# A change to a kernel

A Trainium2 kernel in raw Bass for eight cores. Each change is traced through the code before it is run; then its result is given, and at the end why.

## The inputs

From the reference program:

~~~python
kernel_name = 'mk_conv_seq_d1_conv_nchw192_8aa788'
_drawn_inputs = setup_inputs
def setup_inputs(seed: int = 0):
    np.random.seed(seed)
    _w = jnp.asarray
    def _rec_inputs():
        import jax
        import jax.numpy as jnp
        _gk = jax.random.key(seed)
        x = -0.0001538 + 1 * jax.random.normal(jax.random.fold_in(_gk, 1), (8, 192, 64, 64), jnp.float32)
        return x
    x = _rec_inputs()
    def _L0_conv_setup():
        import jax, jax.numpy as jnp
        import numpy as np
        LATENT = 96
        RDK = LATENT ** 0.5
        key = jax.random.key(seed)
        k1, k2, k3, k4, k5 = jax.random.split(key, 5)
        B, C, H, W = (8, 192, 64, 64)
        x = jax.random.normal(k1, (B, C, H, W), dtype=jnp.float32)
        Wt = jax.random.normal(k2, (3 * LATENT, C), dtype=jnp.float32) * 0.05
        bt = jax.random.normal(k3, (3 * LATENT,), dtype=jnp.float32) * 0.05
        Wd = jax.random.normal(k4, (C, LATENT), dtype=jnp.float32) * 0.05
        bd = jax.random.normal(k5, (C,), dtype=jnp.float32) * 0.05
        return {'x': x, 'Wt': Wt, 'bt': bt, 'Wd': Wd, 'bd': bd}
    _L0_conv_all = _L0_conv_setup()
    _L0_conv_in = {k: v for k, v in _L0_conv_all.items() if k in ('Wt', 'bt', 'Wd', 'bd', )}
    del _L0_conv_all
    return {
        "x": x,
        "L0_conv_Wt": _L0_conv_in["Wt"],
        "L0_conv_bt": _L0_conv_in["bt"],
        "L0_conv_Wd": _L0_conv_in["Wd"],
        "L0_conv_bd": _L0_conv_in["bd"],
    }
def setup_inputs(seed=0):
    import zlib
    import numpy as np
    out = dict(_drawn_inputs(seed))
    spreads = {}
    factors = {'L0_conv_Wt': 4.226}
    for name, (base, spread) in spreads.items():
        noise = np.random.default_rng([zlib.crc32(name.encode()), seed]).standard_normal(out[name].shape)
        drawn = base * np.exp(spread * noise) if base else spread * noise
        out[name] = jnp.asarray(drawn.astype(out[name].dtype))
    for name, factor in factors.items():
        out[name] = (out[name] * factor).astype(out[name].dtype)
    return out
~~~

## The kernel

This version passes the check below. Parts that the changes do not touch are left out, as marked.

~~~python
from contextlib import ExitStack
import numpy as np
import concourse.bass as bass
import concourse.mybir as mybir
from concourse.bass_utils import run_bass_kernel_spmd
F32 = mybir.dt.float32
F32R = mybir.dt.float32r
F16 = mybir.dt.float16
I32 = mybir.dt.int32
ALU = mybir.AluOpType
ACT = mybir.ActivationFunctionType
AX = mybir.AxisListType
P = 128
CHUNK = 512
def attention_conv_kernel(nc, x, x_parts, w_parts, wd, identity, out):
    C, N = x.shape
    L = wd.shape[0] - 1
    W3 = 3 * L
    R = C - P
    BIAS_LO = R + 32
    RB = BIAS_LO + 1
    HALVES = 2
    CH = C // HALVES
    CHUNKS = N // CHUNK
    QT = N // P
    KT = CHUNK // P
    MAXES = KT * CHUNKS
    V2 = 2 * L + 1
    ACC_STRIDE = CHUNK // 2
    HALF = CHUNK // 2
    END_ORDER = (1, 0)
    SCALE = float(L) ** -0.5
    P_SCALE_LOG = 10
    P_SHIFT = P_SCALE_LOG * float(np.log(2.0))
    QK_TOP_LOG = 11
    V_TOP_LOG = 14
    ROW_LOG = 15
    LS = L + 2
    LEAST = 2.0 ** -40
    EXPONENT_BITS = 0x7F800000
    KINDS = "qvk"
    S_RING = 3
    M_RING = 2
    P_RING = 5
    LAG = 2
    FIRST_QB = 2
    PASSES = [(0, 0, KT * FIRST_QB), (0, KT * FIRST_QB, QT)] + [(c, 0, QT) for c in range(1, CHUNKS)]
    LAST_PASS = len(PASSES) - 1
    BASE = [sum(end - first for _, first, end in PASSES[:p]) for p in range(len(PASSES) + 1)]
    TILES = BASE[-1]
    MAX_BASE = [b for b in BASE]
    PASS_OF = [p for p, (_, first, end) in enumerate(PASSES) for _ in range(first, end)]
    QK = [(name[0], int(name[1:])) for name in "k0 q0 q1 q2 q3 q4 q5 q6 q7 k1 k2 k3 k4 k5 k6 k7".split()]
    FROM_PSUM = 3
    TILE_BANK = {"k0": "s0", "q0": "s1", "q1": "s2", "q2": "a0", "q3": "a1", "q4": "a0", "q5": "a1", "q6": "a0",
                 "q7": "a1"}
    Y_USES = [(name[0], int(name[1:])) for name in "v0 v1 k1 k2 k3 k4 v2 v3 f0 v4 v5 v6 v7 k5 k6 k7".split()]
    Y_AT = {(0, 0): ("k", 2), (0, 2): ("k", 3), (0, 4): ("k", 4), (0, 6): ("v", 2),
            (1, 1): ("v", 3), (1, 5): ("v", 4), (1, 9): ("v", 5), (1, 13): ("v", 6), (1, 17): ("v", 7),
            (1, 21): ("k", 5), (2, 5): ("k", 6), (2, 10): ("k", 7)}
    WD_AT = (1, 19)
    FACTOR_AT = (1, 3)
    EARLY_MAXES = 4
    MAX_AT = []
    for p in range(LAST_PASS):
        pairs = (BASE[p + 1] - BASE[p]) // 2
        first, end = (0, pairs - 1) if p == 0 else (1, pairs - 2)
        start = EARLY_MAXES if p == 0 else 0
        due = BASE[p + 2] - BASE[p + 1] - start
        MAX_AT.append({2 * (first + i): range(start + i * due // (end - first), start + (i + 1) * due // (end - first))
                       for i in range(end - first)})
    JOIN_AT = [2 * (BASE[1] - BASE[0]) // 2 - 1] + [BASE[p + 1] - BASE[p] - 4 for p in range(1, LAST_PASS)]
    def maxima_at(p, r):
        due = MAX_AT[p].get(r - r % 2, ()) if p < LAST_PASS else ()
        return due[r % 2:r % 2 + 1], due[2:] if r % 2 else ()
    TURN_AT = [QT - 8] * LAST_PASS + [6]
    PROJECT_AT = [[QT - 5, QT - 1]] * LAST_PASS + [[10, 13]]
    y_view = out.rearrange("(h c) n -> c h n", h=HALVES)
    x_view = x.rearrange("(h c) n -> c h n", h=HALVES)
    ctx = ExitStack()
    with ctx:
        def sb(name, shape, dt=F32):
            return ctx.enter_context(nc.sbuf_tensor(name, shape, dt))
        def bank(name):
            return ctx.enter_context(nc.psum_tensor(name, [P, CHUNK], F32))
        def sem(name):
            return ctx.enter_context(nc.semaphore(name))
        x_stage = sb("x_stage", [P, CHUNKS, 2, CHUNK])
        x_hi = sb("x_hi", [P, CHUNKS, 2, CHUNK], F32R)
        x_lo = sb("x_lo", [P, CHUNKS, 2, CHUNK], F32R)
        w_in = sb("w_in", [P, 3, W3])
        wd_in = sb("wd_in", [L + 1, C])
        wa_hi = sb("wa_hi", [P, W3], F32R)
        wa_lo = sb("wa_lo", [P, W3], F32R)
        wb_mix = sb("wb_mix", [P, W3], F32R)
        wb_bias = sb("wb_bias", [RB, W3], F32R)
        wd_hi = sb("wd_hi", [L + 1, C], F32R)
        wd_lo = sb("wd_lo", [L + 1, C], F32R)
        ident = sb("ident", [P, P])
# ... lines 100 to 106 left out
        stat_diag = sb("stat_diag", [P, 7])
        stat_all = sb("stat_all", [P, 7])
        bound = sb("bound", [P, 3])
        inverse_bound = sb("inverse_bound", [P, 3])
        to_half = sb("to_half", [P, 3])
        v_power = sb("v_power", [P, 1])
        s_scale = sb("s_scale", [P, 1])
        q_hi = sb("q_hi", [LS, N], F16)
        q_lo = sb("q_lo", [L, N], F16)
        k_hi = sb("k_hi", [LS, N + CHUNK], F16)
        k_lo = sb("k_lo", [L, N], F16)
        v_all = sb("v_all", [L, N])
        v_ops = sb("v_ops", [P, QT, V2 + 1], F16)
        v_copied = sb("v_copied", [P, KT, L])
        copied = sb("copied", [L, 3, CHUNK])
        part_max = sb("part_max", [P, KT, CHUNKS])
        neg_max = sb("neg_max", [P, KT])
        max_rows = sb("max_rows", [P, 2, KT], F16)
        minus_row = sb("minus_row", [LS, 1], F16)
        first_factor = sb("first_factor", [P, KT])
        acc_first = sb("acc_first", [P, KT, V2])
        p_hi = sb("p_hi", [P, P_RING, CHUNK], F16)
        p_lo = sb("p_lo", [P, P_RING, CHUNK], F16)
        acc_sb = sb("acc_sb", [P, KT, V2])
        inverse = sb("inverse", [P, KT])
        att = sb("att", [P, KT, L + 1])
        att_hi = sb("att_hi", [L + 1, CHUNK], F32R)
        att_lo = sb("att_lo", [L + 1, CHUNK], F32R)
        y_sb = sb("y_sb", [CH, HALVES, CHUNK])
        wa_in, wb_in, bias_in = (w_in[:, i, :] for i in range(3))
        s_bank = [bank(f"s_bank{i}") for i in range(S_RING)]
        acc_bank = [bank(f"acc_bank{i}") for i in range(2)]
        y_bank = bank("y_bank")
        m_bank = [bank(f"m_bank{i}") for i in range(M_RING)]
        by_name = {"s0": s_bank[0], "s1": s_bank[1], "s2": s_bank[2], "a0": acc_bank[0], "a1": acc_bank[1]}
        end_s_bank = m_bank
        end_turn_bank = [y_bank, m_bank[0]]
        end_y_bank = [s_bank[0:2], [s_bank[2], m_bank[1]]]
        wa_landed = sem("wa_landed")
        wb_landed = sem("wb_landed")
        bias_landed = sem("bias_landed")
        wd_landed = sem("wd_landed")
        ident_in = sem("ident_in")
        bias_rows = sem("bias_rows")
        x_ones_set = sem("x_ones_set")
        columns_set = sem("columns_set")
        w_hi_done = sem("w_hi_done")
# ... lines 154 to 168 left out
        tile_lo_done = sem("tile_lo_done")
        tile_copied = sem("tile_copied")
        copy_lo_done = sem("copy_lo_done")
        v_turned = sem("v_turned")
        v_hi_done = sem("v_hi_done")
        v_copy_done = sem("v_copy_done")
        v_lo_done = sem("v_lo_done")
        wd_scaled = sem("wd_scaled")
        wd_hi_done = sem("wd_hi_done")
        wd_done = sem("wd_done")
        max_made = sem("max_made")
        max_taken = sem("max_taken")
        max_joined = sem("max_joined")
        max_rows_done = sem("max_rows_done")
        max_row_in = sem("max_row_in")
        keys_again = sem("keys_again")
        factor_made = sem("factor_made")
        factor_done = sem("factor_done")
        first_joined = sem("first_joined")
        first_added = sem("first_added")
        s_made = sem("s_made")
        p_done = sem("p_done")
        p_lo_done = sem("p_lo_done")
        pv_done = sem("pv_done")
        acc_out = [sem("acc_out0"), sem("acc_out1")]
        inverse_done = sem("inverse_done")
        acc_joined = sem("acc_joined")
        att_done = sem("att_done")
        att_turned = sem("att_turned")
        att_hi_done = sem("att_hi_done")
        att_lo_done = sem("att_lo_done")
        y_made = sem("y_made")
        x_res_in = sem("x_res_in")
        y_done = sem("y_done")
        y_out = sem("y_out")
        end_s_made = sem("end_s_made")
        end_p_done = sem("end_p_done")
        end_p_lo_done = sem("end_p_lo_done")
        end_pv_done = sem("end_pv_done")
        end_inverse_done = sem("end_inverse_done")
        end_scaled = sem("end_scaled")
        end_scaled_2 = sem("end_scaled_2")
        end_joined = sem("end_joined")
        end_turned = sem("end_turned")
        end_hi_done = sem("end_hi_done")
        end_lo_done = sem("end_lo_done")
        end_made = sem("end_made")
        end_done = sem("end_done")
        HALVES_KNOWN = 7
        S_SCALE_KNOWN = 8
        V_POWER_KNOWN = 9
        def half_cols(a):
            return slice(a * HALF, (a + 1) * HALF)
        def end_sums(s, c0, c1):
            return acc_bank[s // 2][:, (s % 2) * ACC_STRIDE + c0:(s % 2) * ACC_STRIDE + c1]
        def cols(j):
            return slice(j * CHUNK, (j + 1) * CHUNK)
        def pass_cols(p):
            return cols(p)
        def max_cols(p):
            return cols(0 if p <= 1 else p)
        def tile_bank(kind, i):
            name = f"{kind}{i}"
            return by_name[TILE_BANK[name]] if name in TILE_BANK else y_bank
        def wait_qk(eng, kind, i):
            u = QK.index((kind, i))
            if u < FROM_PSUM:
                eng.wait_ge(tile_lo_done, u + 1)
            else:
                eng.wait_ge(copy_lo_done, u - FROM_PSUM + 1)
        def wait_y_free(eng, kind, i):
            at = Y_USES.index((kind, i))
            if at == 0:
                eng.wait_ge(scale_step, 3)
            elif Y_USES[at - 1][0] == "v":
                eng.wait_ge(v_copy_done, Y_USES[at - 1][1] + 1)
            elif Y_USES[at - 1][0] == "f":
                eng.wait_ge(factor_done, 1)
            else:
                eng.wait_ge(tile_copied, QK.index(Y_USES[at - 1]) - FROM_PSUM + 1)
        block = ctx.enter_context(nc.Block())
        @block.sync
        def _(sp):
            def load_x(j):
                for part in range(2):
                    sp.dma_start(x_stage[:, j, part, :], x_parts[:, part, cols(j)]).then_inc(x_in[part][j], 16)
            def move_max_rows(p):
                sp.wait_ge(max_rows_done, 2 * p + 2)
                for r in range(2):
                    row = k_hi[L + r:L + r + 1, pass_cols(p)].rearrange("o (p t) -> o p t", t=KT)
                    sp.dma_start(row, max_rows[:, r, :]).then_inc(max_row_in, 16)
            def load_x_res(c):
                if c >= 1:
                    sp.wait_ge(y_out, 16 * HALVES * c)
                sp.dma_start(y_sb[:, :, :], x_view[:, :, cols(c)]).then_inc(x_res_in, 16)
            def store_y(c):
                for h in range(HALVES):
                    sp.wait_ge(y_done, HALVES * c + h + 1)
                    sp.dma_start(y_view[:, h, cols(c)], y_sb[:, h, :]).then_inc(y_out, 16)
# ... lines 268 to 284 left out
            for n, a in enumerate(END_ORDER):
                for h in range(HALVES):
                    sp.wait_ge(end_done, HALVES * n + h + 1)
                    at = slice((CHUNKS - 1) * CHUNK + a * HALF, (CHUNKS - 1) * CHUNK + (a + 1) * HALF)
                    sp.dma_start(y_view[:, h, at], y_sb[:, h, half_cols(a)]).then_inc(y_out, 16)
            sp.wait_ge(y_out, 16 * HALVES * (CHUNKS + 1))
        @block.gpsimd
        def _(pool):
            nc.gpsimd.memset(ones[:, :], 1.0).then_inc(columns_set, 1)
            nc.gpsimd.memset(stats[:, :], 0.0).then_inc(columns_set, 1)
            pool.wait_ge(columns_set, 2)
            nc.gpsimd.memset(x_lo[R:RB, :, 1, :].bitcast(F32), 1.0).then_inc(x_ones_set, 1)
            for j in range(CHUNKS):
                pool.wait_ge(x_hi_done, 2 * j + 1)
                if j == 0:
                    pool.wait_ge(x_ones_set, 1)
                nc.gpsimd.tensor_tensor(x_lo[:, j, 0, :], x_stage[:, j, 0, :], x_hi[:, j, 0, :], ALU.subtract)\
                    .then_inc(xa_lo_done, 1)
            pool.wait_ge(xa_lo_done, CHUNKS)
            nc.gpsimd.memset(v_ops[:, :, L:L + 1], 1.0).then_inc(columns_set, 1)
            pool.wait_ge(columns_set, 3)
            nc.gpsimd.memset(q_hi[L:LS, :], 2.0 ** ROW_LOG).then_inc(columns_set, 1)
            pool.wait_ge(columns_set, 4)
            nc.gpsimd.memset(minus_row[L:LS, :], -2.0 ** ROW_LOG).then_inc(columns_set, 1)
            pool.wait_ge(columns_set, 5)
            def copy_lo(u):
                kind, i = QK[u]
                n = u - FROM_PSUM
                hi, lo = (q_hi, q_lo) if kind == "q" else (k_hi, k_lo)
                at = max_cols(i + 1) if kind == "k" else cols(i)
                pool.wait_ge(tile_copied, n + 1)
                nc.gpsimd.tensor_tensor(lo[:, cols(i)], copied[:, n % 3, :], hi[0:L, at], ALU.subtract)\
                    .then_inc(copy_lo_done, 1)
            def copied_v_lo(i):
                tiles = slice(i * KT, (i + 1) * KT)
                pool.wait_ge(v_copy_done, i + 1)
                nc.gpsimd.tensor_tensor(v_ops[:, tiles, L + 1:V2], v_copied[:, :, :], v_ops[:, tiles, 0:L],
                                        ALU.subtract).then_inc(v_lo_done, 1)
            copied_v_lo(0)
            for u in range(FROM_PSUM, QK.index(("q", 6))):
                copy_lo(u)
            copied_v_lo(1)
            for u in range(QK.index(("q", 6)), QK.index(("k", 1))):
                copy_lo(u)
            for kind, i in Y_USES[2:Y_USES.index(("v", 7))]:
                if kind == "f":
                    continue
                if kind == "v":
                    copied_v_lo(i)
                else:
                    copy_lo(QK.index((kind, i)))
                if (kind, i) == ("v", 2):
                    for half in range(2):
                        pool.wait_ge(acc_out[half], 1)
                    nc.gpsimd.tensor_tensor(acc_first[:, :, 0:L], acc_first[:, :, 0:L], acc_first[:, :, L + 1:V2],
                                            ALU.add).then_inc(first_joined, 1)
                    pool.wait_ge(wd_landed, 16)
                    pool.wait_ge(scale_step, V_POWER_KNOWN)
                    nc.gpsimd.tensor_tensor(wd_in[0:L, :], wd_in[0:L, :], v_power[0:L, :].broadcast_to([L, C]),
                                            ALU.mult).then_inc(wd_scaled, 1)
                if (kind, i) == ("v", 5):
                    pool.wait_ge(first_joined, 1)
                    pool.wait_ge(factor_done, 1)
                    nc.gpsimd.tensor_tensor(acc_first[:, :, 0:L + 1], acc_first[:, :, 0:L + 1],
                                            first_factor[:, :].unsqueeze(2).broadcast_to([P, KT, L + 1]), ALU.mult)\
                        .then_inc(first_joined, 1)
            copied_v_lo(CHUNKS - 1)
            pool.wait_ge(wd_scaled, 1)
            pool.wait_ge(wd_hi_done, 1)
            nc.gpsimd.tensor_tensor(wd_lo[:, :], wd_in[:, :], wd_hi[:, :], ALU.subtract).then_inc(wd_done, 1)
            copy_lo(QK.index(("k", 5)))
            for c in range(CHUNKS - 1):
                if c == 1:
                    copy_lo(QK.index(("k", 6)))
                    copy_lo(QK.index(("k", 7)))
                for half in range(2):
                    pool.wait_ge(acc_out[half], c + 2)
                nc.gpsimd.tensor_tensor(acc_sb[:, :, 0:L], acc_sb[:, :, 0:L], acc_sb[:, :, L + 1:V2], ALU.add)\
                    .then_inc(acc_joined, 1)
                pool.wait_ge(acc_joined, c + 1)
                if c == 0:
                    pool.wait_ge(first_joined, 2)
                    nc.gpsimd.tensor_tensor(acc_sb[:, :, 0:L + 1], acc_sb[:, :, 0:L + 1], acc_first[:, :, 0:L + 1],
                                            ALU.add).then_inc(first_added, 1)
                    pool.wait_ge(first_added, 1)
                pool.wait_ge(inverse_done, c + 1)
                if c >= 1:
                    pool.wait_ge(att_turned, c)
                nc.gpsimd.tensor_tensor(att[:, :, :], acc_sb[:, :, 0:L + 1],
                                        inverse[:, :].unsqueeze(2).broadcast_to([P, KT, L + 1]), ALU.mult)\
                    .then_inc(att_done, 1)
        @block.tensor
        def _(pe):
            def max_product(p, n):
                number = MAX_BASE[p] + n
                kt, qb = n % KT, PASSES[p][1] // KT + n // KT
                if p <= 1 and kt == 0:
                    pe.wait_ge(tile_hi_done, QK.index(("q", qb)) + 1)
                if p >= 2 and n == 0:
                    pe.wait_ge(tile_hi_done, QK.index(("k", p - 1)) + 1)
                if number < M_RING:
                    pe.wait_ge(v_out, CHUNKS - M_RING + number + 1)
# ... lines 387 to 391 left out
            def make_tile(kind, i):
                s = slice(KINDS.index(kind) * L, (KINDS.index(kind) + 1) * L)
                first = (kind, i) == ("v", 0)
                if kind == "v":
# ... lines 396 to 398 left out
                else:
                    o = tile_bank(kind, i)[0:L, :]
                    if kind == "k" and i >= 1:
                        wait_y_free(pe, kind, i)
                    elif kind == "q" and i >= 4:
                        pe.wait_ge(tile_copied, QK.index(("q", i - 2)) - FROM_PSUM + 1)
                if first:
                    pe.wait_ge(w_hi_done, 1)
# ... lines 407 to 423 left out
            def turn_stats():
                pe.wait_ge(ident_in, 16)
                pe.wait_ge(columns_set, 2)
                pe.wait_ge(stat_done, 5)
                nc.tensor.transpose(y_bank[:, 0:P], stats[:, :], ident[:, :]).then_inc(stat_turned, 1)
            def spread_stats():
                pe.wait_ge(scale_step, 2)
                nc.tensor.matmul(y_bank[:, P:P + 7], ones[:, :], stat_diag[:, :], start=True, stop=True)\
                    .then_inc(stat_spread, 1)
            def turn_v(i):
                pe.wait_ge(v_out, i + 1)
                wait_y_free(pe, "v", i)
                for t in range(KT):
                    q = slice(i * CHUNK + t * P, i * CHUNK + (t + 1) * P)
                    last = nc.tensor.transpose(y_bank[:, t * L:(t + 1) * L], v_all[:, q], ident[0:L, 0:L])
                last.then_inc(v_turned, 1)
            def first_drop():
                wait_y_free(pe, "f", 0)
                for s in range(KT):
                    for p, sign in ((1, q_hi[L:LS, 0:1]), (0, minus_row[L:LS, :])):
                        keys = slice(pass_cols(p).start + s * P, pass_cols(p).start + (s + 1) * P)
                        last = nc.tensor.matmul(y_bank[:, s:s + 1], k_hi[L:LS, keys], sign, start=p == 1, stop=p == 0)
                last.then_inc(factor_made, 1)
            def lo_scores(g):
                p = PASS_OF[g]
                c, first, _ = PASSES[p]
                t = first + g - BASE[p]
                if g >= S_RING:
                    pe.wait_ge(p_lo_done, g - S_RING + 1)
                else:
                    pe.wait_ge(tile_lo_done, g + 1)
                if g == BASE[p]:
                    wait_qk(pe, "k", c)
                    if p == 1:
                        pe.wait_ge(keys_again, 16)
                if c == 0 and t % KT == 0:
                    wait_qk(pe, "q", t // KT)
                q = slice(t * P, (t + 1) * P)
                dst = s_bank[g % S_RING][:, :]
                nc.tensor.matmul(dst, q_hi[0:L, q], k_lo[:, cols(c)], start=True, stop=False)
                nc.tensor.matmul(dst, q_lo[:, q], k_hi[0:L, pass_cols(p)], start=False, stop=False)
            def hi_scores(g):
                p = PASS_OF[g]
                t = PASSES[p][1] + g - BASE[p]
                if g == 0:
                    pe.wait_ge(columns_set, 5)
                if g == BASE[p]:
                    pe.wait_ge(max_row_in, 32 * (p + 1))
                q = slice(t * P, (t + 1) * P)
                dst = s_bank[g % S_RING][:, :]
                nc.tensor.matmul(dst, q_hi[:, q], k_hi[:, pass_cols(p)], start=False, stop=True).then_inc(s_made, 1)
            def last_scores():
                pe.wait_ge(max_taken, MAXES * CHUNKS)
                c = CHUNKS - 1
                q = slice((QT - 1) * P, QT * P)
                k_at = pass_cols(LAST_PASS)
                for a in END_ORDER:
                    dst = end_s_bank[a][:, 0:HALF]
                    lo = slice(c * CHUNK + a * HALF, c * CHUNK + (a + 1) * HALF)
                    hi = slice(k_at.start + a * HALF, k_at.start + (a + 1) * HALF)
                    nc.tensor.matmul(dst, q_hi[0:L, q], k_lo[:, lo], start=True, stop=False)
                    nc.tensor.matmul(dst, q_lo[:, q], k_hi[0:L, hi], start=False, stop=False)
                    nc.tensor.matmul(dst, q_hi[:, q], k_hi[:, hi], start=False, stop=True).then_inc(end_s_made, 1)
            def key_sums(g, s):
                p = PASS_OF[g]
                t = PASSES[p][1] + g - BASE[p]
                starts, stops = g == BASE[p], g == BASE[p + 1] - 1
                k = slice(s * P, (s + 1) * P)
                a = (s % 2) * ACC_STRIDE
                hi = (p_hi, V2)
                lo = (p_lo, L + 1)
                for part, (parts, width) in enumerate((hi, lo) if starts else (lo, hi)):
                    last = nc.tensor.matmul(acc_bank[s // 2][:, a:a + width], parts[:, g % P_RING, k],
                                            v_ops[:, t, 0:width], start=(starts and s % 2 == 0 and part == 0),
                                            stop=(stops and s % 2 == 1 and part == 1), skip_group_check=True)
                return last
            def add_pv(g):
                p = PASS_OF[g]
                t = PASSES[p][1] + g - BASE[p]
                if p <= 1 and t % KT == 0:
                    pe.wait_ge(v_lo_done, t // KT + 1)
                if g == 0:
                    pe.wait_ge(tile_copied, QK.index(("q", 7)) - FROM_PSUM + 1)
                if g == BASE[p] and p >= 1:
                    for half in range(2):
                        pe.wait_ge(acc_out[half], p)
                pe.wait_ge(p_lo_done, g + 1)
                for s in range(KT):
                    last = key_sums(g, s)
                last.then_inc(pv_done, 1)
            def add_last_pv():
                for n, a in enumerate(END_ORDER):
                    pe.wait_ge(end_p_lo_done, n + 1)
                    for s in range(2 * a, 2 * a + 2):
                        last = key_sums(TILES - 1, s)
                    last.then_inc(end_pv_done, 1)
            def turn_att(c):
                pe.wait_ge(att_done, c + 1)
                if c == 0:
                    pe.wait_ge(tile_copied, len(QK) - FROM_PSUM)
                else:
                    pe.wait_ge(y_done, HALVES * c)
                for s in range(KT):
                    last = nc.tensor.transpose(y_bank[0:L + 1, s * P:(s + 1) * P], att[:, s, :], ident[:, :])
                last.then_inc(att_turned, 1)
            def project(c, h):
                if h == 0:
                    pe.wait_ge(att_lo_done, c + 1)
                    if c == 0:
                        pe.wait_ge(wd_done, 1)
                else:
                    pe.wait_ge(y_done, HALVES * c + h)
                s = slice(h * CH, (h + 1) * CH)
                o = y_bank[0:CH, :]
                nc.tensor.matmul(o, wd_hi[:, s], att_hi[:, :], start=True, stop=False)
                nc.tensor.matmul(o, wd_lo[:, s], att_hi[:, :], start=False, stop=False)
                nc.tensor.matmul(o, wd_hi[:, s], att_lo[:, :], start=False, stop=True).then_inc(y_made, 1)
# ... lines 541 to 574 left out
            for g0 in range(0, TILES, 2):
# ... lines 576 to 579 left out
                for g in scored:
                    r = g - BASE[p]
                    if g == TILES - 1:
                        last_scores()
# ... lines 584 to 596 left out
                    if p >= 2:
                        if r == TURN_AT[p]:
                            turn_att(p - 2)
                        if r in PROJECT_AT[p]:
                            project(p - 2, PROJECT_AT[p].index(r))
                for g in (g0, g0 + 1):
                    if g >= LAG:
                        add_pv(g - LAG)
                    for n in maxima_at(p, g - BASE[p])[1]:
                        max_product(p + 1, n)
            for g in range(TILES - LAG, TILES - 1):
# ... lines 608 to 628 left out
        def _(act):
            exp_scale = nc.scalar.alloc_register("exp_scale")
            def split_x(j, part):
                act.wait_ge(x_in[part][j], 16)
                nc.scalar.activation(x_hi[:, j, part, :], x_stage[:, j, part, :], ACT.Copy).then_inc(x_hi_done, 1)
            def v_to_sbuf(i):
                act.wait_ge(v_made, i + 1)
                nc.scalar.activation(v_all[:, cols(i)], m_bank[i % M_RING][0:L, :], ACT.Copy).then_inc(v_out, 1)
            def tile_hi(kind, i):
                u = QK.index((kind, i))
                act.wait_ge(tile_made, u + 1)
                kind_at = KINDS.index(kind)
                src = tile_bank(kind, i)[0:L, :]
                dst = q_hi[0:L, cols(i)] if kind == "q" else k_hi[0:L, max_cols(i + 1)]
                scale = to_half[0:L, kind_at:kind_at + 1]
                nc.scalar.activation(dst, src, ACT.Copy, scale=scale).then_inc(tile_hi_done, 1)
                if u >= FROM_PSUM:
                    n = u - FROM_PSUM
                    if n >= 3:
                        act.wait_ge(copy_lo_done, n - 2)
                    nc.scalar.activation(copied[:, n % 3, :], src, ACT.Copy, scale=scale).then_inc(tile_copied, 1)
            def turned_v_hi(i):
                act.wait_ge(v_turned, i + 1)
                src = y_bank[:, 0:KT * L].rearrange("p (t l) -> p t l", t=KT)
                scale = to_half[:, 1:2]
                nc.scalar.activation(v_ops[:, i * KT:(i + 1) * KT, 0:L], src, ACT.Copy, scale=scale)\
                    .then_inc(v_hi_done, 1)
                if i >= 1:
                    act.wait_ge(v_lo_done, i)
                nc.scalar.activation(v_copied[:, :, :], src, ACT.Copy, scale=scale).then_inc(v_copy_done, 1)
            def acc_to_sbuf(p):
                act.wait_ge(pv_done, BASE[p + 1])
                if p >= 2:
                    act.wait_ge(att_done, p - 1)
                dst = acc_sb if p >= 1 else acc_first
                nc.scalar.activation(dst[:, 0:2, :],
                                     acc_bank[0][:, :].rearrange("p (s v) -> p s v", s=2)[:, :, 0:V2], ACT.Copy)\
                    .then_inc(acc_out[0], 1)
            def turned_att_hi(c):
                act.wait_ge(att_turned, c + 1)
                if c >= 1:
                    act.wait_ge(y_made, HALVES * c)
                nc.scalar.activation(att_hi[:, :], y_bank[0:L + 1, :], ACT.Copy).then_inc(att_hi_done, 1)
            def exponentials(g):
                act.wait_ge(s_made, g + 1)
                if g >= P_RING:
                    act.wait_ge(pv_done, g - P_RING + 1)
                s = s_bank[g % S_RING][:, :]
                nc.scalar.activation(p_hi[:, g % P_RING, :], s, ACT.Exp, bias=P_SHIFT, scale=exp_scale)
                nc.scalar.activation(s, s, ACT.Exp, bias=P_SHIFT, scale=exp_scale).then_inc(p_done, 1)
            def last_exponentials():
                g = TILES - 1
                act.wait_ge(pv_done, g - P_RING + 1)
                for n, a in enumerate(END_ORDER):
                    act.wait_ge(end_s_made, n + 1)
                    s = end_s_bank[a][:, 0:HALF]
                    nc.scalar.activation(p_hi[:, g % P_RING, half_cols(a)], s, ACT.Exp, bias=P_SHIFT, scale=exp_scale)
                    nc.scalar.activation(s, s, ACT.Exp, bias=P_SHIFT, scale=exp_scale).then_inc(end_p_done, 1)
            nc.scalar.dma_start(w_in[:, 1, :], w_parts[:, 1, :]).then_inc(wb_landed, 16)
            nc.scalar.dma_start(w_in[R:RB, 2, :], w_parts[R:RB, 2, :]).then_inc(bias_landed, 16)
            act.wait_ge(columns_set, 1)
            nc.scalar.activation(warm[:, :], ones[:, 0:1], ACT.Exp)
            act.wait_ge(wa_landed, 16)
            nc.scalar.activation(wa_hi[:, :], wa_in, ACT.Copy).then_inc(w_hi_done, 1)
            act.wait_ge(wb_landed, 16)
            nc.scalar.activation(wb_mix[:, :], wb_in, ACT.Copy).then_inc(w_hi_done, 1)
            for part in range(2):
                split_x(0, part)
            for j in range(1, CHUNKS):
                for part in range(2):
                    split_x(j, part)
                if j >= 2:
                    v_to_sbuf(j - 2)
            for i in range(CHUNKS - 2, CHUNKS):
                v_to_sbuf(i)
            act.wait_ge(scale_step, HALVES_KNOWN)
            tile_hi("k", 0)
            tile_hi("q", 0)
            tile_hi("q", 1)
            turned_v_hi(0)
            for i in range(2, 6):
                tile_hi("q", i)
            turned_v_hi(1)
            tile_hi("q", 6)
            tile_hi("q", 7)
            tile_hi("k", 1)
            act.wait_ge(scale_step, S_SCALE_KNOWN)
            nc.scalar.reg_load(exp_scale, s_scale[0:1, 0:1].bitcast(I32))
            for g in range(TILES):
                p = PASS_OF[g]
                r = g - BASE[p]
                if g == TILES - 1:
                    last_exponentials()
                else:
                    exponentials(g)
                if r == LAG - 1 and p >= 1:
                    acc_to_sbuf(p - 1)
                if (p, r) in Y_AT:
                    kind, i = Y_AT[p, r]
                    if kind == "v":
                        turned_v_hi(i)
                    else:
                        tile_hi(kind, i)
                if (p, r) == FACTOR_AT:
                    act.wait_ge(factor_made, 1)
                    nc.scalar.activation(first_factor[:, :], y_bank[:, 0:KT], ACT.Exp, scale=exp_scale)\
                        .then_inc(factor_done, 1)
                if (p, r) == WD_AT:
                    act.wait_ge(wd_scaled, 1)
                    nc.scalar.activation(wd_hi[:, :], wd_in[:, :], ACT.Copy).then_inc(wd_hi_done, 1)
                if p >= 2 and r == TURN_AT[p]:
                    turned_att_hi(p - 2)
            act.wait_ge(att_turned, CHUNKS - 1)
            act.wait_ge(end_inverse_done, 2)
            for s in range(2 * END_ORDER[1], 2 * END_ORDER[1] + 2):
                nc.scalar.activation(att[:, s, :], end_sums(s, 0, L + 1), ACT.Copy, scale=inverse[:, s:s + 1])\
                    .then_inc(end_scaled_2, 1)
            act.wait_ge(y_made, HALVES * (CHUNKS - 1))
            for n, a in enumerate(END_ORDER):
                act.wait_ge(end_turned, n + 1)
                nc.scalar.activation(att_hi[:, half_cols(a)], end_turn_bank[a][0:L + 1, 0:HALF], ACT.Copy)\
                    .then_inc(end_hi_done, 1)
        @block.vector
        def _(dve):
            def take_max(p, n):
                number = MAX_BASE[p] + n
                kt, qb = n % KT, PASSES[p][1] // KT + n // KT
                dve.wait_ge(max_made, number + 1)
                nc.vector.tensor_reduce(part_max[:, kt, qb:qb + 1], m_bank[number % M_RING][:, :], axis=AX.X,
                                        op=ALU.max).then_inc(max_taken, 1)
            def join_max(p):
                dve.wait_ge(max_taken, MAX_BASE[p + 1])
                nc.vector.tensor_reduce(neg_max[:, :], part_max[:, :, 0:PASSES[p][2] // KT], axis=AX.X, op=ALU.max,
                                        negate=True).then_inc(max_joined, 1)
            def split_max(p):
                dve.wait_ge(max_joined, p + 1)
                if p >= 1:
                    dve.wait_ge(max_row_in, 32 * p)
                nc.vector.tensor_scalar(max_rows[:, 0, :], neg_max[:, :], 2.0 ** -ROW_LOG, None, ALU.mult)\
                    .then_inc(max_rows_done, 1)
                dve.wait_ge(max_rows_done, 2 * p + 1)
                nc.vector.scalar_tensor_tensor(max_rows[:, 1, :], neg_max[:, :], 2.0 ** -ROW_LOG,
                                               max_rows[:, 0, :], ALU.mult, ALU.subtract).then_inc(max_rows_done, 1)
            def x_maximum(j):
                for part in range(2):
                    dve.wait_ge(x_in[part][j], 16)
                nc.vector.tensor_reduce(x_part_max[:, j:j + 1], x_stage[:, j, :, :], axis=AX.XY, op=ALU.max,
                                        apply_absolute_value=True).then_inc(x_max_done, 1)
# ... lines 777 to 793 left out
            def xb_lo(j):
                dve.wait_ge(x_hi_done, 2 * j + 2)
                nc.vector.tensor_tensor(x_lo[0:R, j, 1, :], x_stage[0:R, j, 1, :], x_hi[0:R, j, 1, :], ALU.subtract)\
                    .then_inc(xb_lo_done, 1)
            def x_all_maximum():
                dve.wait_ge(bound_part, 5)
                dve.wait_ge(x_max_done, CHUNKS)
                nc.vector.tensor_reduce(stats[:, 0:1], x_part_max[:, :], axis=AX.X, op=ALU.max).then_inc(stat_done, 2)
# ... lines 802 to 824 left out
            def held_lo(kind, i):
                u = QK.index((kind, i))
                hi, lo = (q_hi, q_lo) if kind == "q" else (k_hi, k_lo)
                kind_at = KINDS.index(kind)
                dve.wait_ge(tile_hi_done, u + 1)
                nc.vector.scalar_tensor_tensor(lo[:, cols(i)], tile_bank(kind, i)[0:L, :],
                                               to_half[0:L, kind_at:kind_at + 1], hi[0:L, cols(i)], ALU.mult,
                                               ALU.subtract).then_inc(tile_lo_done, 1)
            def acc_to_sbuf(p):
                dve.wait_ge(pv_done, BASE[p + 1])
                if p >= 2:
                    dve.wait_ge(att_done, p - 1)
                dst = acc_sb if p >= 1 else acc_first
                nc.vector.tensor_copy(dst[:, 2:4, :],
                                      acc_bank[1][:, :].rearrange("p (s v) -> p s v", s=2)[:, :, 0:V2])\
                    .then_inc(acc_out[1], 1)
            def invert(c):
                if c == 0:
                    dve.wait_ge(first_added, 1)
                else:
                    for half in range(2):
                        dve.wait_ge(acc_out[half], c + 2)
                nc.vector.reciprocal(inverse[:, :], acc_sb[:, :, L]).then_inc(inverse_done, 1)
            def turned_att_lo(c):
                dve.wait_ge(att_hi_done, c + 1)
                nc.vector.tensor_tensor(att_lo[:, :], y_bank[0:L + 1, :], att_hi[:, :], ALU.subtract)\
                    .then_inc(att_lo_done, 1)
            def add_x(c, h):
                if h == 0:
                    dve.wait_ge(x_res_in, 16 * (c + 1))
                dve.wait_ge(y_made, HALVES * c + h + 1)
                nc.vector.tensor_tensor(y_sb[:, h, :], y_bank[0:CH, :], y_sb[:, h, :], ALU.add).then_inc(y_done, 1)
            def lo_exponentials(g):
                dve.wait_ge(p_done, g + 1)
                nc.vector.tensor_tensor(p_lo[:, g % P_RING, :], s_bank[g % S_RING][:, :], p_hi[:, g % P_RING, :],
                                        ALU.subtract).then_inc(p_lo_done, 1)
            def last_lo_exponentials():
                g = TILES - 1
                for n, a in enumerate(END_ORDER):
                    dve.wait_ge(end_p_done, n + 1)
                    nc.vector.tensor_tensor(p_lo[:, g % P_RING, half_cols(a)], end_s_bank[a][:, 0:HALF],
                                            p_hi[:, g % P_RING, half_cols(a)], ALU.subtract).then_inc(end_p_lo_done, 1)
            nc.vector.memset(wb_bias[R:BIAS_LO, :].bitcast(F32), 0.0).then_inc(bias_rows, 1)
            dve.wait_ge(w_hi_done, 1)
            nc.vector.tensor_tensor(wa_lo[:, :], wa_in, wa_hi[:, :], ALU.subtract).then_inc(w_lo_done, 1)
            dve.wait_ge(wb_landed, 16)
            dve.wait_ge(bias_rows, 1)
# ... lines 872 to 875 left out
            dve.wait_ge(w_hi_done, 2)
            nc.vector.tensor_tensor(wb_mix[R:P, :], wb_in[R:P, :], wb_mix[R:P, :], ALU.subtract).then_inc(w_lo_done, 1)
            dve.wait_ge(bias_rows, 4)
            nc.vector.tensor_tensor(wb_bias[BIAS_LO:RB, :], bias_in[BIAS_LO:RB, :], wb_bias[BIAS_LO:RB, :],
                                    ALU.subtract).then_inc(w_lo_done, 1)
            for j in range(CHUNKS - 1):
                if j == 0:
# ... lines 883 to 889 left out
            xb_lo(CHUNKS - 1)
            find_scales()
            held_lo("k", 0)
            take_max(0, 0)
            take_max(0, 1)
            held_lo("q", 0)
            for n in range(2, KT * FIRST_QB):
                take_max(0, n)
            join_max(0)
            split_max(0)
            held_lo("q", 1)
            for n in range(EARLY_MAXES):
                take_max(1, n)
            for g in range(TILES):
                p = PASS_OF[g]
                r = g - BASE[p]
                for behind in maxima_at(p, r):
                    for n in behind:
                        take_max(p + 1, n)
                if r == LAG - 1 and p >= 1:
                    acc_to_sbuf(p - 1)
                if g == TILES - 1:
                    last_lo_exponentials()
                else:
                    lo_exponentials(g)
                if p < LAST_PASS and r == JOIN_AT[p]:
                    join_max(p + 1)
                    split_max(p + 1)
                if p >= 2:
                    if r == LAG + 1:
                        invert(p - 2)
                    if r == TURN_AT[p]:
                        turned_att_lo(p - 2)
                    if r in PROJECT_AT[p]:
                        add_x(p - 2, PROJECT_AT[p].index(r))
            dve.wait_ge(att_done, CHUNKS - 1)
            for n, a in enumerate(END_ORDER):
                dve.wait_ge(end_pv_done, n + 1)
                sums = acc_bank[a][:, :].rearrange("p (s v) -> p s v", s=2)[:, :, L]
                nc.vector.reciprocal(inverse[:, 2 * a:2 * a + 2], sums).then_inc(end_inverse_done, 1)
            dve.wait_ge(end_inverse_done, 1)
            for s in range(2 * END_ORDER[0], 2 * END_ORDER[0] + 2):
                nc.vector.tensor_scalar(att[:, s, :], end_sums(s, 0, L + 1), inverse[:, s:s + 1], None, ALU.mult)\
                    .then_inc(end_scaled, 1)
            for n, a in enumerate(END_ORDER):
                for s in range(2 * a, 2 * a + 2):
                    if n == 0:
# ... lines 937 to 941 left out
            for n, a in enumerate(END_ORDER):
                dve.wait_ge(end_hi_done, n + 1)
                nc.vector.tensor_tensor(att_lo[:, half_cols(a)], end_turn_bank[a][0:L + 1, 0:HALF],
                                        att_hi[:, half_cols(a)], ALU.subtract).then_inc(end_lo_done, 1)
            dve.wait_ge(x_res_in, 16 * CHUNKS)
            for n, a in enumerate(END_ORDER):
# ... lines 948 to 951 left out
def build_program(C, N, L):
    nc = bass.Bass("TRN2", target_bir_lowering=False)
    shapes = {"x": [C, N], "x_parts": [P, 2, N], "w_parts": [P, 3, 3 * L], "wd": [L + 1, C], "identity": [P, P]}
    args = [nc.dram_tensor(n, s, F32, kind="ExternalInput").ap() for n, s in shapes.items()]
    out = nc.dram_tensor("y", [C, N], F32, kind="ExternalOutput").ap()
    attention_conv_kernel(nc, *args, out)
    return nc
def in_parts(rows):
    return np.stack([rows[:P], np.concatenate([rows[P:], rows[P:]])], axis=1)
def kernel(x, L0_conv_Wt, L0_conv_bt, L0_conv_Wd, L0_conv_bd):
    x = np.asarray(x)
    w, bt, wd, bd = (np.asarray(a) for a in (L0_conv_Wt, L0_conv_bt, L0_conv_Wd, L0_conv_bd))
    B, C, H, W = x.shape
    pixels = np.ascontiguousarray(x.reshape(B, C, H * W))
    bias = np.broadcast_to(bt, (P, 1, bt.shape[0]))
    shared = {
        "w_parts": np.ascontiguousarray(np.concatenate([in_parts(w.T), bias], axis=1)),
        "wd": np.ascontiguousarray(np.concatenate([wd.T, bd[None]])),
        "identity": np.eye(P, dtype=np.float32),
# ... lines 971 to 976 left out
~~~

## The check

Each version is built for the chip and then run in the instruction-level simulator with its race detector on. The run must end, and the outputs must be finite and agree with the reference within bounds. A version can fail by a data race, a semaphore race, a deadlock, NaN or inf, wrong values, a read of memory that it has not written, or a refusal by the build. The simulator fills memory that was never written with NaN and refuses most reads of bytes that still belong to an earlier tile.

## Change 1, to the kernel above

~~~diff
--- before.py
+++ after.py
@@ -73,6 +73,8 @@
     def maxima_at(p, r):
         due = MAX_AT[p].get(r - r % 2, ()) if p < LAST_PASS else ()
         return due[r % 2:r % 2 + 1], due[2:] if r % 2 else ()
+    POOL_LO = list(range(BASE[1]))
+    POOL_BEHIND = {("k", 2): [0], ("k", 3): [1, 2], ("k", 4): [3, 4], ("v", 2): [5, 6], ("v", 3): [7]}
     TURN_AT = [QT - 8] * LAST_PASS + [6]
     PROJECT_AT = [[QT - 5, QT - 1]] * LAST_PASS + [[10, 13]]
     y_view = out.rearrange("(h c) n -> c h n", h=HALVES)
@@ -127,6 +129,7 @@
         acc_first = sb("acc_first", [P, KT, V2])
         p_hi = sb("p_hi", [P, P_RING, CHUNK], F16)
         p_lo = sb("p_lo", [P, P_RING, CHUNK], F16)
+        p_full = sb("p_full", [P, 2, CHUNK])
         acc_sb = sb("acc_sb", [P, KT, V2])
         inverse = sb("inverse", [P, KT])
         att = sb("att", [P, KT, L + 1])
@@ -189,6 +192,7 @@
         s_made = sem("s_made")
         p_done = sem("p_done")
         p_lo_done = sem("p_lo_done")
+        pool_lo_done = sem("pool_lo_done")
         pv_done = sem("pv_done")
         acc_out = [sem("acc_out0"), sem("acc_out1")]
         inverse_done = sem("inverse_done")
@@ -236,6 +240,16 @@
                 eng.wait_ge(tile_lo_done, u + 1)
             else:
                 eng.wait_ge(copy_lo_done, u - FROM_PSUM + 1)
+        def wait_s_free(eng, g):
+            if g in POOL_LO:
+                eng.wait_ge(p_done, g + 1)
+            else:
+                eng.wait_ge(p_lo_done, g + 1 - sum(h <= g for h in POOL_LO))
+        def wait_p_lo(eng, g):
+            if g in POOL_LO:
+                eng.wait_ge(pool_lo_done, POOL_LO.index(g) + 1)
+            else:
+                eng.wait_ge(p_lo_done, g + 1 - sum(h <= g for h in POOL_LO))
         def wait_y_free(eng, kind, i):
             at = Y_USES.index((kind, i))
             if at == 0:
@@ -326,9 +340,17 @@
             copied_v_lo(1)
             for u in range(QK.index(("q", 6)), QK.index(("k", 1))):
                 copy_lo(u)
+            def pool_lo(g):
+                n = POOL_LO.index(g)
+                pool.wait_ge(p_done, g + 1)
+                nc.gpsimd.tensor_tensor(p_lo[:, g % P_RING, :], p_full[:, n % 2, :], p_hi[:, g % P_RING, :],
+                                        ALU.subtract).then_inc(pool_lo_done, 1)
             for kind, i in Y_USES[2:Y_USES.index(("v", 7))]:
                 if kind == "f":
                     continue
+                if (kind, i) in POOL_BEHIND:
+                    for g in POOL_BEHIND[kind, i]:
+                        pool_lo(g)
                 if kind == "v":
                     copied_v_lo(i)
                 else:
@@ -449,7 +471,7 @@
                 c, first, _ = PASSES[p]
                 t = first + g - BASE[p]
                 if g >= S_RING:
-                    pe.wait_ge(p_lo_done, g - S_RING + 1)
+                    wait_s_free(pe, g - S_RING)
                 else:
                     pe.wait_ge(tile_lo_done, g + 1)
                 if g == BASE[p]:
@@ -507,7 +529,7 @@
                 if g == BASE[p] and p >= 1:
                     for half in range(2):
                         pe.wait_ge(acc_out[half], p)
-                pe.wait_ge(p_lo_done, g + 1)
+                wait_p_lo(pe, g)
                 for s in range(KT):
                     last = key_sums(g, s)
                 last.then_inc(pv_done, 1)
@@ -675,7 +697,14 @@
                     act.wait_ge(pv_done, g - P_RING + 1)
                 s = s_bank[g % S_RING][:, :]
                 nc.scalar.activation(p_hi[:, g % P_RING, :], s, ACT.Exp, bias=P_SHIFT, scale=exp_scale)
-                nc.scalar.activation(s, s, ACT.Exp, bias=P_SHIFT, scale=exp_scale).then_inc(p_done, 1)
+                if g in POOL_LO:
+                    n = POOL_LO.index(g)
+                    if n >= 2:
+                        act.wait_ge(pool_lo_done, n - 1)
+                    full = p_full[:, n % 2, :]
+                else:
+                    full = s
+                nc.scalar.activation(full, s, ACT.Exp, bias=P_SHIFT, scale=exp_scale).then_inc(p_done, 1)
             def last_exponentials():
                 g = TILES - 1
                 act.wait_ge(pv_done, g - P_RING + 1)
@@ -705,8 +734,9 @@
             tile_hi("k", 0)
             tile_hi("q", 0)
             tile_hi("q", 1)
+            tile_hi("q", 2)
             turned_v_hi(0)
-            for i in range(2, 6):
+            for i in range(3, 6):
                 tile_hi("q", i)
             turned_v_hi(1)
             tile_hi("q", 6)
@@ -910,7 +940,7 @@
                     acc_to_sbuf(p - 1)
                 if g == TILES - 1:
                     last_lo_exponentials()
-                else:
+                elif g not in POOL_LO:
                     lo_exponentials(g)
                 if p < LAST_PASS and r == JOIN_AT[p]:
                     join_max(p + 1)
~~~

### Trace

1. The diff in order.
   - `POOL_LO = list(range(BASE[1]))` and `POOL_BEHIND` place tiles in Pool's stream.
   - `p_full` is a new [P, 2, 512] fp32 SBUF buffer.
   - `pool_lo_done` is a new semaphore.
   - `wait_s_free` and `wait_p_lo` choose a semaphore and value per tile.
   - `pool_lo(g)` on Pool reads `p_full` and `p_hi`, and writes `p_lo`.
   - `lo_scores` and `add_pv` on PE use the new helpers.
   - `exponentials` on ACT sends the full exponential to `p_full` for pooled tiles.
   - `tile_hi("q", 2)` moves ahead of `turned_v_hi(0)`.
   - DVE skips `lo_exponentials` for pooled tiles.

2. Numbers. N = 4096, so QT = 32, CHUNKS = 8 and KT = 4. PASSES starts (0,0,8), (0,8,32), (1,0,32). BASE = 0, 8, 32, 64 and so on, with TILES = 256. `POOL_LO` is 0..7, and `POOL_BEHIND` names each of 0..7 once.

3. Space. In bytes per partition:
   - The three x buffers take 98304; `w_in` and `wd_in` 4224; the split weights 6144; `ident` 512. Sum: 109184.
   - The q and k buffers take 33792, `v_all` 16384, `v_ops` 12416, `v_copied` 1536, `copied` 6144. Sum: 179456.
   - The two accumulator copies take 6176, `p_hi` and `p_lo` 10240, `att` 1552, `att_hi` and `att_lo` 4096, `y_sb` 4096. Sum: 205616.
   - `p_full` adds 4096, giving 209712.

   The Trainium skill's SBUF page gives about 208 KiB usable, leaving about 3,100 bytes. `ones` and `stats`, each 128 columns wide as their transpose and matmul uses show, take 1024, and the printed small buffers a few hundred. A few declarations are in omitted lines, so the total cannot be closed, but nothing printed overruns the limit.

4. Operands of `pool_lo`. Does any touch PSUM, which GpSimd cannot reach? `p_full`, `p_hi` and `p_lo` are all SBUF. Shapes are [128, 512] on each side. Legal; this is why the full exponential was redirected away from `s_bank`.

5. Score bank reuse. `lo_scores(3)` calls `wait_s_free(pe, 0)`, which is `p_done >= 1`. That increment sits on the second ACTIVATE of tile 0; both read bank s0, and the ScalarE queue is strict FIFO. Nobody else reads s0 for a pooled tile, since DVE skips it. `lo_scores(11)` waits for tile 8: `p_lo_done >= 8 + 1 - 8 = 1`, DVE's first increment. A late one, g = 255's predecessor 252 if it were asked for, gives 253 - 8 = 245, matching DVE's count. The counts hold.

6. Ring of `p_full`. Can ACT overwrite a slot before Pool has read it? Tile 2 has n = 2 and waits `pool_lo_done >= 1`, tile 0's subtraction, which used slot 0. Tile 7 waits for 6, tile 5's, which used slot 1. Ordered. Pool's read of a fresh slot waits `p_done >= g + 1`, after both exponentials.

7. Ring of `p_lo`, five slots. `pool_lo(5)` writes slot 0, formerly tile 0. `exponentials(5)` waits `pv_done >= 1` before raising `p_done` to 6, and Pool waits for 6. DVE's tile 8 takes slot 3 after ACT waits `pv_done >= 4`, so tile 3 has been consumed. Closed.

8. The moved `tile_hi("q", 2)`. Here u = 3 and n = 0, so it has no `copy_lo_done` wait; its source is bank a0, and the QK order of `tile_made`, `tile_hi_done` and `tile_copied` is kept. It now precedes `v_copy_done` 1, so PE must produce q2 without needing v0's copy; the PE prologue is omitted, so its order is not judged.

9. Pool's stream. `Y_USES[2:...]` runs k1, k2, k3, k4, v2, v3, f0, v4, v5, v6. The emitted order is: `copy_lo` k1; `pool_lo(0)`; `copy_lo` k2; `pool_lo(1)`, `(2)`; `copy_lo` k3; `(3)`, `(4)`; `copy_lo` k4; `(5)`, `(6)`; `copied_v_lo(2)`; the v2 branch; then `pool_lo(7)`; `copied_v_lo(3)`.
   Early trips against ACT: `exponentials(3)` needs `pool_lo_done >= 2`, behind `copy_lo` k2, whose tile ACT handles at (0, 0). `exponentials(5)` needs 4, behind k3, handled at (0, 2). `exponentials(7)` needs 6, behind k4, handled at (0, 4). None of these closes a cycle.

10. Does the v2 branch need tile 7? It runs `for half in range(2): pool.wait_ge(acc_out[half], 1)`. The only increments of `acc_out` are in the two `acc_to_sbuf` functions. The first call, p = 0, comes at r == LAG - 1 of pass 1 and begins with `wait_ge(pv_done, BASE[p + 1])`, that is `pv_done >= 8`.

11. `add_pv` raises `pv_done` once per tile, so 8 needs `add_pv(7)`. That calls `wait_p_lo(pe, 7)`, which is `pool_lo_done >= POOL_LO.index(7) + 1 = 8`. Only eight `pool_lo` calls exist, and the eighth is `pool_lo(7)`, listed under `("v", 3)`. It stands in the iteration after v2, behind Pool's wait for `acc_out`. Before it the semaphore can reach only 7.

12. The ring is closed: Pool waits `acc_out >= 1`; ACT and DVE wait `pv_done >= 8`; PE waits `pool_lo_done >= 8`; Pool would supply it only past its own wait. Before the change DVE supplied tile 7's `p_lo`, with no dependence on Pool. No alternative increment exists in the printed code, and timing cannot break the ring, since each engine issues its stream in program order. ACT stops after `exponentials(9)`, DVE before `lo_exponentials(9)`, PE at tile 7's value sums.

13. Weighing. The new rings, bank reuse and operand kinds hold, and space appears to fit with a small unseen remainder. The cycle through tile 7 is certain on every schedule and is met early, at the start of pass 1. No race on the printed path precedes it. The forecast is a deadlock.

Verdict before the run: it deadlocks (chance of passing: 2 in 100).

### Result

The version deadlocked.

~~~text
DeadlockException: Deadlock detected!
simulate(): machine quiescent with 5 timeline(s) still parked — deadlock:
  Core 0: ACT waits for PE, PE waits for PL, PL waits for ACT.
  Core 0: ACT is stuck at I-4793 (EventSemaphore, just before kernel.py:686): pv_done (Sem163) is 7 and must be >= 8. PE I-732 (Matmult, kernel.py:518) would add 1, but comes 8 instructions after I-724, where PE is stuck; 247 more instructions would add to it.
  Core 0: PE is stuck at I-724 (EventSemaphore, just before kernel.py:518): pool_lo_done (Sem162) is 7 and must be >= 8. PL I-223 (TensorTensor, kernel.py:346) would add 1, but comes 7 instructions after I-216, where PL is stuck.
  Core 0: PL is stuck at I-216 (EventSemaphore, just before kernel.py:361): acc_out0 (Sem164) is 0 and must be >= 1. ACT I-4794 (Activation, kernel.py:686) would add 1, but comes 1 instruction after I-4793, where ACT is stuck; 7 more instructions would add to it.
  Core 0: DVE is stuck at I-6038 (EventSemaphore, just before kernel.py:868): pv_done (Sem163) is 7 and must be >= 8. PE I-732 (Matmult, kernel.py:518) would add 1, but comes 8 instructions after I-724, where PE is stuck; 247 more instructions would add to it.
  Core 0: SP is stuck at I-74 (EventSemaphore, just before kernel.py:273): max_rows_done (Sem152) is 4 and must be >= 6. DVE I-6148 (TensorScalarPtr, kernel.py:797) would add 1, but comes 110 instructions after I-6038, where DVE is stuck; 13 more instructions would add to it.
~~~

## Trying a fix

Steps 10 to 12 found this ring: PL I-216 waits with `acc_out0` at 0, PE I-724 waits with `pool_lo_done` at 7, ACT I-4793 and DVE I-6038 wait with `pv_done` at 7. `pool_lo(7)` must precede the v2 branch; `POOL_BEHIND` alone places it, under `("v", 3)`.

~~~diff
--- before.py
+++ after.py
@@ -75,5 +75,5 @@
         return due[r % 2:r % 2 + 1], due[2:] if r % 2 else ()
     POOL_LO = list(range(BASE[1]))
-    POOL_BEHIND = {("k", 2): [0], ("k", 3): [1, 2], ("k", 4): [3, 4], ("v", 2): [5, 6], ("v", 3): [7]}
+    POOL_BEHIND = {("k", 2): [0], ("k", 3): [1, 2], ("k", 4): [3, 4], ("v", 2): [5, 6, 7]}
     TURN_AT = [QT - 8] * LAST_PASS + [6]
     PROJECT_AT = [[QT - 5, QT - 1]] * LAST_PASS + [[10, 13]]
~~~

Pool now raises `pool_lo_done` to 8 before waiting for `acc_out`. `exponentials(7)` needs `pool_lo_done >= 6` and `pv_done >= 3`, both available earlier. The moved call delays `copied_v_lo(2)`, whose count 3 is first needed by `add_pv(8)` and `turned_v_hi(3)`, both after tile 7's exponentials. The remaining risk is an omitted wait still using the old `p_lo_done` total, which the deadlock would have hidden; the printed counts make that unlikely. Chance of passing: 90 in 100.

The patched version passed the check.

The run confirms that all eight `pool_lo` calls can stand before the `acc_out` wait. It met no second fault, and the left-out lines hold no wait that breaks under the new `p_lo_done` total in this run; the patched version was not run on a chip. The ring is removed and all of Pool's tiles stay on Pool. Given up is one overlap: `copied_v_lo(2)` now follows tile 7's exponentials and subtraction.

## Why change 1 failed

The deciding rule comes from the code and the message: a wait holds the later instructions of its own engine, so an increment placed behind a wait cannot feed that wait. The passing kernel was protected because DVE made tile 7's `p_lo` in `lo_exponentials`, ahead of its own `acc_to_sbuf(0)`.

A chip would hang too: the Trainium skill's page on debugging hangs lists unsatisfiable semaphore waits as a cause. Not run on a chip.

The trace in hindsight. Steps 10 to 12 decided it, and the message confirms the three values they rest on. One clause of step 12 is too strong: before the change DVE's tile 7 did depend on Pool, since `exponentials(7)` waits for `pv_done` at 3 and `add_pv(0)` waits for `v_lo_done`, which Pool raises. That Pool work stands before the `acc_out` wait, so the ring and the forecast are unaffected.

The space sum in step 3 recounts to 209712 bytes. The omitted declarations left it open; the build accepted the kernel, since the simulator ran it. Step 8 left the order of q2 and v0 to omitted PE lines; ACT passed that point and reached pass 1, so the order did not block. The patched version passed with the rings and counts of steps 5 to 7 unchanged.

To carry over. When work moves to another engine's stream, take each wait already in that stream and follow what it needs back to its producers. The moved instruction must stand before any wait that depends on its own result, here the last tile of the pass before the `acc_out` wait.
